# A change to a kernel

A Trainium2 kernel in Tile for eight cores. Each change is traced through the code before it is run; then its result is given, and at the end why.

## The inputs

From the reference program:

~~~python
kernel_name = 'mk_perceiver_d1_seqx_r8_e1b402'
~~~

The reference program's inputs, by name, type and shape, before any split over the cores:

~~~text
x: bfloat16 [4, 128, 128]
ctx_1024: bfloat16 [4, 2048, 128]
fside_BxSxS2_0: bfloat16 [4, 128, 2048]
mask_Bx1x1xS2_ff0: bfloat16 [4, 1, 1, 2048]
L0_xattn_Wq: bfloat16 [4, 128, 16, 64]
L0_xattn_Wk: bfloat16 [4, 128, 16, 64]
L0_xattn_Wv: bfloat16 [4, 128, 16, 64]
L0_xattn_Wo: bfloat16 [4, 16, 64, 128]
L0_xattn_Wth: bfloat16 [4, 1, 32]
L0_xattn_bth: bfloat16 [4, 32]
L0_xattn_Wto: bfloat16 [4, 32, 1]
L0_xattn_bto: bfloat16 [4, 1]
L0_xattn_Wf1: bfloat16 [4, 128, 512]
L0_xattn_bf1: bfloat16 [4, 512]
L0_xattn_Wf2: bfloat16 [4, 512, 128]
L0_xattn_bf2: bfloat16 [4, 128]
L0_attn_Wq: bfloat16 [16, 128, 8]
L0_attn_bq: bfloat16 [16, 8]
L0_attn_Wk: bfloat16 [16, 128, 8]
L0_attn_bk: bfloat16 [16, 8]
L0_attn_Wv: bfloat16 [16, 128, 8]
L0_attn_bv: bfloat16 [16, 8]
L0_attn_Wo: bfloat16 [128, 128]
L0_attn_bo: bfloat16 [128]
L0_ffn_gate_w: bfloat16 [8, 128]
L0_ffn_w1: bfloat16 [8, 128, 512]
L0_ffn_b1: bfloat16 [8, 512]
L0_ffn_w2: bfloat16 [8, 512, 128]
L0_ffn_b2: bfloat16 [8, 128]
~~~

## The kernel

This version passes the check below.

~~~python
import concourse.bass as bass
from concourse import mybir
BF = mybir.dt.bfloat16
F32 = mybir.dt.float32
HF = mybir.dt.float16
I32 = mybir.dt.int32
AF = mybir.ActivationFunctionType
ALU = mybir.AluOpType
AX = mybir.AxisListType
L = 4
NT = 16
G = 2
def input_shard_spec():
    b = ("core_a", "core_b")
    h = ("core_a", "core_b", "hbm")
    return {
        "x": (b, "hbm", None),
        "ctx_1024": (b, None, None),
        "fside_BxSxS2_0": (b, "hbm", None),
        "mask_Bx1x1xS2_ff0": (b, None, None, None),
        "L0_xattn_Wq": (None, None, h, None),
        "L0_xattn_Wk": (None, None, h, None),
        "L0_xattn_Wv": (None, None, h, None),
        "L0_xattn_Wo": (None, h, None, None),
    }
def bc(ap, axis, n):
    a = ap.unsqueeze(axis)
    shape = list(a.shape)
    shape[axis] = n
    return a.to_broadcast(shape)
def kernel(tc, ins, outs):
    nc = tc.nc
    V, S, P, T = nc.vector, nc.scalar, nc.gpsimd, nc.tensor
    out = outs[0]
    ins = {k: v[tuple(slice(None) for _ in v.shape)] for k, v in ins.items()}
    out = out[:, :, :]
    from contextlib import ExitStack
    with ExitStack() as es:
        const = es.enter_context(tc.sbuf_pool(name="const", bufs=1))
        wk = es.enter_context(tc.sbuf_pool(name="wk", bufs=2))
        psS = es.enter_context(tc.psum_pool(name="psS", bufs=2))
        psA = es.enter_context(tc.psum_pool(name="psA", bufs=1))
        psM = es.enter_context(tc.psum_pool(name="psM", bufs=2))
        R_BF1, R_MASK, R_BF2 = 12, 28, 44
        R_BQ, R_BK, R_B1, R_GW, R_BO = 0, 1, 2, 34, 42
        xin = const.tile([128, 128], BF, name="xin")
        rows = const.tile([128, 128], BF, name="rows")
        rows2 = const.tile([128, 128], BF, name="rows2")
        V.memset(rows[:], 0.0)
        V.memset(xin[:], 0.0)
        dbc = const.tile([128, G, 4, 8, 512], BF, name="dbc")
        fs = ins["fside_BxSxS2_0"]
        fnat = wk.tile([128, 2048], BF, tag="mk", name="fnat", bufs=3)
        V.memset(fnat[64:128, :], 0.0)
        def load_dbc(g, ch, n):
            for j in range(4):
                r = 32 * g + 8 * j
                nc.sync.dma_start(
                    out=dbc[32 * j:32 * j + 32, g, ch, 0:n, :],
                    in_=bc(fs[0, r:r + n, 512 * ch:512 * ch + 512], 0, 32))
        for i, n in enumerate(("L0_xattn_Wth", "L0_xattn_bth", "L0_xattn_Wto")):
            src = ins[n].flatten().rearrange("(l k) -> l k", l=4)
            nc.sync.dma_start(out=rows[4 * i:4 * i + 4, :].rearrange("l (j k) -> l j k", j=4),
                              in_=bc(src, 1, 4))
        nc.sync.dma_start(out=fnat[0:64, :], in_=fs[0, :, :])
        S.dma_start(out=rows[R_BF1:R_BF1 + 16, :],
                    in_=ins["L0_xattn_bf1"].flatten().rearrange("(r c) -> r c", c=128))
        S.dma_start(out=rows[R_BF2:R_BF2 + 4, :], in_=ins["L0_xattn_bf2"][:, :])
        S.dma_start(out=xin[0:64, :], in_=ins["x"][0, :, :])
        hw = wk.tile([128, 4, L, 128], BF, tag="mkp", name="hw", bufs=2)
        for i, n in enumerate(("L0_xattn_Wq", "L0_xattn_Wk", "L0_xattn_Wv")):
            nc.sync.dma_start(out=hw[:, i], in_=ins[n].rearrange("l d n h -> d l (n h)"))
        nc.sync.dma_start(out=hw[:, 3], in_=ins["L0_xattn_Wo"].rearrange("l n h d -> (n h) l d"))
        mkb = const.tile([128, NT], BF, name="mkb")
        P.dma_start(out=mkb[:].rearrange("p (c i) -> p c i", i=4),
                    in_=ins["mask_Bx1x1xS2_ff0"].flatten().rearrange("(c p i) -> p c i", p=128, i=4))
        bto = const.tile([128, L], BF, name="bto")
        P.dma_start(out=bto[:], in_=bc(ins["L0_xattn_bto"].flatten(), 0, 128))
        for ch in range(4):
            load_dbc(0, ch, 4)
        ctxn = const.tile([128, NT, 128], BF, name="ctxn")
        nc.sync.dma_start(out=ctxn[:].rearrange("p (c i) d -> p c i d", i=4), in_=ins["ctx_1024"][0].rearrange("(c p i) d -> p c i d", p=128, i=4))
        wf1 = const.tile([128, L, 512], BF, name="wf1")
        wf2 = const.tile([128, L, 4, 128], BF, name="wf2")
        def load_ffn(l):
            nc.sync.dma_start(out=wf1[:, l], in_=ins["L0_xattn_Wf1"][l])
            nc.sync.dma_start(out=wf2[:, l], in_=ins["L0_xattn_Wf2"][l].rearrange("(c p) d -> p c d", p=128))
        load_dbc(1, 0, 4)
        load_dbc(1, 1, 4)
        load_ffn(0)
        load_dbc(1, 2, 4)
        load_dbc(1, 3, 4)
        for l in range(1, L):
            load_ffn(l)
        aw = const.tile([128, 3, 16, 8], BF, name="aw")
        for i, n in enumerate(("L0_attn_Wq", "L0_attn_Wk", "L0_attn_Wv")):
            nc.sync.dma_start(out=aw[:, i], in_=ins[n].rearrange("h d k -> d h k"))
        awo = const.tile([128, 128], BF, name="awo")
        nc.sync.dma_start(out=awo[:], in_=ins["L0_attn_Wo"][:, :])
        abv = const.tile([128, 128], BF, name="abv")
        nc.sync.dma_start(out=abv[:], in_=bc(ins["L0_attn_bv"].flatten(), 0, 128))
        eb2 = const.tile([128, 128], BF, name="eb2")
        P.memset(eb2[:], 0.0)
        P.memset(rows2[:], 0.0)
        nc.sync.dma_start(out=eb2[0:8, :], in_=ins["L0_ffn_b2"][:, :])
        nc.sync.dma_start(out=rows2[R_BQ:R_BQ + 1, :], in_=ins["L0_attn_bq"].flatten().unsqueeze(0))
        nc.sync.dma_start(out=rows2[R_BK:R_BK + 1, :], in_=ins["L0_attn_bk"].flatten().unsqueeze(0))
        nc.sync.dma_start(out=rows2[R_BO:R_BO + 1, :], in_=ins["L0_attn_bo"].flatten().unsqueeze(0))
        nc.sync.dma_start(out=rows2[R_B1:R_B1 + 32, :], in_=ins["L0_ffn_b1"].flatten().rearrange("(r c) -> r c", c=128))
        nc.sync.dma_start(out=rows2[R_GW:R_GW + 8, :], in_=ins["L0_ffn_gate_w"][:, :])
        ones = const.tile([128, 128], F32, name="ones")
        V.memset(ones[:], 1.0)
        idf = const.tile([128, 128], F32, name="idf")
        P.affine_select(out=idf[:], in_=ones[:], pattern=[[-1, 128]], compare_op=ALU.is_equal,
                        fill=0.0, base=0, channel_multiplier=1)
        idb = const.tile([128, 128], BF, name="idb")
        V.tensor_copy(idb[:], idf[:])
        idh = const.tile([128, 128], HF, name="idh")
        V.tensor_copy(idh[:], idf[:])
        blk4 = const.tile([128, 4], F32, name="blk4")
        V.tensor_reduce(out=blk4[:], in_=idf[:].rearrange("p (j k) -> p j k", j=4), axis=AX.X, op=ALU.add)
        hm = const.tile([128, 8], BF, name="hm")
        hmt = const.tile([128, 16], F32, name="hmt")
        V.tensor_reduce(out=hmt[:], in_=idf[:].rearrange("p (j k) -> p j k", j=16), axis=AX.X, op=ALU.add)
        V.tensor_add(out=hm[:], in0=hmt[:, 0:8], in1=hmt[:, 8:16])
        selI = const.tile([128, 64], HF, name="selI")
        V.tensor_add(out=selI[:], in0=idf[:, 0:64], in1=idf[:, 64:128])
        half = const.tile([128, 2], F32, name="half")
        V.memset(half[:, 0:1], 0.5)
        V.memset(half[:, 1:2], -0.5)
        mean = const.tile([128, 128], F32, name="mean")
        V.memset(mean[:], 1.0 / 128)
        cen = const.tile([128, 128], F32, name="cen")
        V.tensor_sub(out=cen[:], in0=idf[:], in1=mean[:])
        def misc(shape, dt):
            return psM.tile(shape, dt, tag="misc", name="misc")
        pc = const.tile([128, 128], F32, name="pc")
        t_ = misc([128, 128], BF)
        T.transpose(t_[:], rows[:], idb[:])
        V.tensor_copy(pc[:], t_[:])
        def small(shape, name):
            return const.tile(shape, F32, name=name)
        w_, b_, c_ = pc[:, 0:4], pc[:, 4:8], pc[:, 8:12]
        rw = small([128, L], "rw")
        V.reciprocal(rw[:], w_)
        tau = small([128, L], "tau")
        V.scalar_tensor_tensor(out=tau[:], in0=b_, scalar=-1.0, in1=rw[:], op0=ALU.mult, op1=ALU.mult)
        V.tensor_scalar(out=tau[:], in0=tau[:], scalar1=3.0e38, scalar2=-3.0e38, op0=ALU.min, op1=ALU.max)
        gt = small([128, L], "gt")
        V.tensor_scalar(out=gt[:], in0=w_, scalar1=0.0, scalar2=None, op0=ALU.is_gt)
        lt = small([128, L], "lt")
        V.tensor_scalar(out=lt[:], in0=w_, scalar1=0.0, scalar2=None, op0=ALU.is_lt)
        sg = small([128, L], "sg")
        V.tensor_sub(out=sg[:], in0=gt[:], in1=lt[:])
        cf = small([128, 2, L], "cf")
        V.tensor_mul(out=cf[:], in0=pc[:, 0:8].rearrange("p (a l) -> p a l", a=2), in1=bc(c_, 1, 2))
        vals = small([128, 2, L], "vals")
        V.tensor_mul(out=vals[:], in0=cf[:], in1=bc(lt[:], 1, 2))
        zb = small([128, L], "zb")
        V.tensor_scalar(out=zb[:], in0=w_, scalar1=0.0, scalar2=None, op0=ALU.is_equal)
        V.tensor_mul(out=zb[:], in0=zb[:], in1=c_)
        rb = small([128, L], "rb")
        V.tensor_scalar_max(rb[:], b_, 0.0)
        V.tensor_mul(out=zb[:], in0=zb[:], in1=rb[:])
        V.tensor_add(out=vals[:, 1], in0=vals[:, 1], in1=zb[:])
        V.tensor_mul(out=cf[:], in0=cf[:], in1=bc(sg[:], 1, 2))
        chi = const.tile([128, 2, L], BF, name="chi")
        V.tensor_copy(chi[:], cf[:])
        clo = small([128, 2, L], "clo")
        V.tensor_sub(out=clo[:], in0=cf[:], in1=chi[:])
        coef = const.tile([128, L, 4, 4], BF, name="coef")
        for a in range(2):
            V.tensor_tensor(out=coef[:, :, 2 * a, :], in0=bc(chi[:, a, :], 2, 4), in1=bc(blk4[:], 1, L), op=ALU.mult)
            V.tensor_tensor(out=coef[:, :, 2 * a + 1, :], in0=bc(clo[:, a, :], 2, 4), in1=bc(blk4[:], 1, L), op=ALU.mult)
        quart = const.tile([128, 128], BF, name="quart")
        V.memset(quart[:], 0.25)
        vh = const.tile([128, 2, 8], BF, name="vh")
        V.tensor_copy(vh[:, 0], vals[:].rearrange("p a l -> p (a l)"))
        V.tensor_sub(out=vh[:, 1], in0=vals[:].rearrange("p a l -> p (a l)"), in1=vh[:, 0])
        off_ = misc([128, 8], F32)
        for a in range(2):
            T.matmul(off_[:], lhsT=quart[:], rhs=vh[:, a], start=(a == 0), stop=(a == 1))
        offs = small([128, 2, L], "offs")
        V.tensor_copy(offs[:], off_[:].rearrange("p (a l) -> p a l", a=2))
        V.tensor_add(out=offs[:, 1], in0=offs[:, 1], in1=bto[:])
        fw = const.tile([128, L, 8, 2, 2, 128], HF, name="fw")
        hT3 = wk.tile([128, L, 3, 128], BF, tag="mkp", name="hT3", bufs=2)
        fm2 = [wk.tile([128, 2, 2, 2, 128], HF, tag="hs", name="fm") for l in range(2)]
        fm = [fm2[l // 2][:, l % 2] for l in range(L)]
        def fuse(l):
            t_ = misc([128, 3, 128], BF)
            for i in range(3):
                T.transpose(t_[:, i], hw[:, i, l], idb[:])
            S.copy(hT3[:, l], t_[:])
            for a in range(2):
                t_ = misc([128, 2, 128], F32)
                r = slice(64 * a, 64 * a + 64)
                T.matmul(t_[:, 0], lhsT=hT3[r, l, 0], rhs=hT3[r, l, 1], start=True, stop=True)
                T.matmul(t_[:, 1], lhsT=hT3[r, l, 2], rhs=hw[r, 3, l], start=True, stop=True)
                S.mul(fm[l][:, 0, a], t_[:, 0], 0.125)
                S.copy(fm[l][:, 1, a], t_[:, 1])
        def gather(layers):
            fwr = [fw[:, l].rearrange("p r a h c -> p r (a h c)") for l in layers]
            with tc.collective(replica_groups=[list(range(8))], shared_outs=fwr, sems=len(layers)) as cc:
                for i, l in enumerate(layers):
                    cc.remote_dma_broadcast_einops(fwr[i], fm[l].rearrange("p a h c -> p (a h c)"),
                                                   remote_sem=cc.sems[i], repeat="R p f -> S p R f")
                for i, l in enumerate(layers):
                    cc.wait_inc(cc.sems[i], 16, acquire=[fwr[i]])
        fuse(0)
        gather([0])
        def spread(g, eng):
            bsel = wk.tile([128, 4, 4, 32], BF, tag="E", name="bsel", bufs=8)
            V.tensor_copy(bsel[:], bc(idf[:, 32 * g:32 * g + 32].rearrange("p (j o q) -> p o q j", o=2, q=4)[:, 1], 3, 32))
            for ch in range(4):
                for f_ in range(4, 8):
                    t_ = psS.tile([128, 512], F32, tag="sp", name="bd")
                    T.matmul(t_[:], lhsT=bsel[:, f_ - 4].rearrange("p j k -> p (j k)"), rhs=fnat[:, 512 * ch:512 * ch + 512],
                             start=True, stop=True)
                    eng[f_ % 2](dbc[:, g, ch, f_, :], t_[:])
        spread(0, (V.tensor_copy, S.copy))
        dT = const.tile([128, NT, 64], BF, name="dT")
        for i in range(0, NT, 8):
            t_ = misc([128, 8, 128], BF)
            for k in range(8):
                c_ = 512 * ((i + k) // 4) + (i + k) % 4
                T.transpose(t_[:, k, :], fnat[:, c_:c_ + 509:4], idb[:])
            V.tensor_copy(dT[:, i:i + 8, :], t_[:, :, 0:64])
        ctxT = const.tile([128, NT, 128], BF, name="ctxT")
        ctxa = const.tile([128, NT, 130], BF, name="ctxa")
        em = const.tile([128, NT], F32, name="em")
        def prep_ctx():
            for i in range(0, NT, 8):
                t_ = misc([128, 8, 128], BF)
                for k in range(8):
                    T.transpose(t_[:, k, :], ctxn[:, i + k, :], idb[:])
                (V.tensor_copy if i else S.copy)(ctxT[:, i:i + 8, :], t_[:])
            S.activation(em[:], mkb[:], AF.Exp)
            P.tensor_tensor(out=ctxa[:, :, 0:128], in0=ctxn[:], in1=bc(em[:], 2, 128), op=ALU.mult)
            V.tensor_copy(ctxa[:, :, 128], em[:])
        xT = const.tile([128, 64], F32, name="xT")
        t_ = misc([128, 128], BF)
        T.transpose(t_[:], xin[:], idb[:])
        V.tensor_copy(xT[:], t_[:, 0:64])
        bf1b = const.tile([128, 16], BF, name="bf1b")
        V.tensor_copy(bf1b[:], pc[:, R_BF1:R_BF1 + 16])
        nb1 = const.tile([128, 16], F32, name="nb1")
        V.tensor_scalar_mul(nb1[:], pc[:, R_BF1:R_BF1 + 16], -1.0)
        c2 = const.tile([128, L], F32, name="c2")
        def prep_c2(l):
            t_ = misc([128, 1], F32)
            for c in range(4):
                T.matmul(t_[:], lhsT=wf2[:, l, c], rhs=bf1b[:, 4 * l + c:4 * l + c + 1], start=(c == 0), stop=(c == 3))
            V.tensor_add(out=c2[:, l:l + 1], in0=t_[:], in1=pc[:, R_BF2 + l:R_BF2 + l + 1])
        xfin = const.tile([128, 64], F32, name="xfin")
        rcp = const.tile([128, L, G, 4], F32, name="rcp")
        okm = const.tile([128, 80], F32, name="okm")
        mcols = mkb[:]
        V.tensor_scalar(out=okm[:, 32:48], in0=mcols, scalar1=-20.0, scalar2=None, op0=ALU.is_ge)
        V.scalar_tensor_tensor(out=okm[:, 48:64], in0=mcols, scalar=20.0, in1=okm[:, 32:48], op0=ALU.is_le, op1=ALU.mult)
        V.scalar_tensor_tensor(out=okm[:, 32:48], in0=mcols, scalar=-1000.0, in1=okm[:, 48:64], op0=ALU.is_le, op1=ALU.add)
        mneg = const.tile([128, L], F32, name="mneg")
        def bias_f(l, g, done):
            for ch in range(4):
                ps = psA.tile([128, 4, 4, 4, 8], F32, tag="mlp", name="mlp", bufs=2)
                for hh in range(2):
                    src = dbc[:, g, ch, 4 * hh:4 * hh + 4, :]
                    mk = wk.tile([128, 4, 512], BF, tag="mk", name="mk", bufs=3)
                    V.tensor_scalar(out=mk[:], in0=src, scalar1=tau[:, l:l + 1], scalar2=None, op0=ALU.is_gt)
                    for fp in range(4):
                        for i in range(4):
                            T.matmul(ps[:, i, :, :, 4 * hh + fp], lhsT=mk[:, fp, i:512:4],
                                     rhs=coef[:, l], start=True, stop=True)
                    yield
                psv = ps[:].rearrange("p i c j f -> p c i (j f)")
                lo = wk.tile([128, 2, 4, 32], F32, tag="lo", name="lo", bufs=2)
                for a in range(2):
                    S.activation(lo[:, a], psv[:, 2 * a + 1], AF.Identity, bias=offs[:, a, l:l + 1])
                ab = wk.tile([128, 2, 4, 32], F32, tag="ab", name="ab", bufs=3)
                V.tensor_tensor(out=ab[:], in0=lo[:], in1=psv[:, 0:4:2], op=ALU.add)
                P.tensor_mul(out=ab[:, 0], in0=ab[:, 0], in1=dT[:, 4 * ch:4 * ch + 4, 32 * g:32 * g + 32])
                first = g == 0 and ch == 0
                f = wk.tile([128, 4, 32], F32, tag="f", name="f", bufs=3)
                if first:
                    mx = wk.tile([128, 1], F32, tag="mx", name="mx")
                    V.tensor_tensor_reduce(out=f[:], in0=ab[:, 0], in1=ab[:, 1], op0=ALU.add, op1=ALU.max,
                                           scale=1.0, scalar=-3.0e38, accum_out=mx[:])
                    mt = misc([128, 128], F32)
                    T.transpose(mt[:], bc(mx[:, 0], 1, 128), idf[:])
                    V.tensor_reduce(out=mneg[:, l:l + 1], in_=mt[:], axis=AX.X, op=ALU.max, negate=True)
                else:
                    P.tensor_tensor(out=f[:], in0=ab[:, 0], in1=ab[:, 1], op=ALU.add)
                done(ch, f)
                yield
        def bias_block(l, g, E):
            def done(ch, f):
                S.activation(E[:, 4 * ch:4 * ch + 4, :], f[:], AF.Exp, bias=mneg[:, l:l + 1])
            yield from bias_f(l, g, done)
        sqp = [const.tile([128, 128], F32, name=f"sqp{i}") for i in range(3)]
        for t in sqp:
            P.memset(t[:], 0.0)
        def norm(x, kind, slot, *dsts):
            n = x.shape[-1]
            pp = misc([128, 256], F32)
            T.matmul(pp[:, 0:n], lhsT=cen[:], rhs=x, start=True, stop=True)
            sq = sqp[slot]
            S.activation(sq[:, 0:n], pp[:, 0:n], AF.Square)
            T.matmul(pp[:, 64:65], lhsT=sq[:], rhs=mean[:, 0:1], start=True, stop=True)
            xc = wk.tile([128, 64], F32, tag="xc", name="xc", bufs=3)
            S.copy(xc[:, 0:n], pp[:, 0:n])
            nr = wk.tile([128, 2], F32, tag="nr", name="nr", bufs=3)
            v, r = nr[:, 0:1], nr[:, 1:2]
            V.tensor_scalar_add(v, pp[:, 64:65], 1e-5 if kind == "ln" else 0.0)
            P.tensor_tensor(out=r, in0=v, in1=half[:, 1:2] if kind == "ln" else half[:, 0:1], op=ALU.pow)
            if kind == "n":
                V.tensor_scalar_add(r, r, 1e-6)
                V.reciprocal(r, r)
            dg = wk.tile([128, 64], F32, tag="dg", name="dg", bufs=3)
            V.tensor_scalar_mul(dg[:, 0:n], idf[:, 0:n], r)
            T.matmul(pp[:, 128:128 + n], lhsT=ones[:], rhs=dg[:, 0:n], start=True, stop=True)
            for d in dsts:
                V.tensor_tensor(out=d, in0=pp[:, 128:128 + n], in1=xc[:, 0:n], op=ALU.mult)
        def head(l, k, h):
            return fw[:, l, h // 2, k, h % 2]
        def queries(l, g, x):
            xn = wk.tile([128, 32], HF, tag=f"xn{g}", name="xn")
            norm(x, "n", g, xn[:])
            qq = misc([128, 16, 32], F32)
            for h in range(16):
                T.matmul(qq[:, h], lhsT=head(l, 0, h), rhs=xn[:], start=True, stop=True)
            qs = wk.tile([128, 512], HF, tag=f"qs{g}", name="qs")
            S.copy(qs[:], qq[:].rearrange("p h f -> p (h f)"))
            return qs
        def pv_step(pv, pt, i, t):
            for b in range(4):
                T.matmul(pv[:, b // 2, (b % 2) * 129:(b % 2) * 129 + 129], lhsT=pt[:, i, b * 128:(b + 1) * 128],
                         rhs=ctxa[:, t, 0:129], start=(t == 0 and b % 2 == 0), stop=(t == NT - 1 and b % 2 == 1),
                         skip_group_check=True)
        def attend(l, g, qs, E, pv):
            for tp in range(NT // 2):
                es_ = wk.tile([128, 2, 512], HF, tag="es", name="es", bufs=3)
                for i in range(2):
                    t = 2 * tp + i
                    sp = psS.tile([128, 512], F32, tag="sp", name="sp")
                    T.matmul(sp[:], lhsT=ctxT[:, t, :], rhs=qs[:], start=True, stop=True)
                    S.activation(es_[:, i, :], sp[:], AF.Exp)
                pt = wk.tile([128, 2, 512], HF, tag="pt", name="pt", bufs=3)
                V.tensor_tensor(out=pt[:].rearrange("p i (h f) -> p i h f", f=32),
                                in0=es_[:].rearrange("p i (h f) -> p i h f", f=32),
                                in1=bc(E[:, 2 * tp:2 * tp + 2, :], 2, 16), op=ALU.mult)
                for i in range(2):
                    pv_step(pv, pt, i, 2 * tp + i)
                yield
        def post(l, g, pv, x, rc):
            pvv = pv[:, :, 0:258].rearrange("p a (b c) -> p a b c", b=2)
            V.reciprocal(rc.rearrange("p (a b) -> p a b", a=2), pvv[:, :, :, 128])
            un = wk.tile([128, 4, 128], HF, tag="un", name="un")
            V.tensor_tensor(out=un[:].rearrange("p (a b) c -> p a b c", a=2), in0=pvv[:, :, :, 0:128],
                            in1=bc(rc.rearrange("p (a b) -> p a b", a=2), 3, 128), op=ALU.mult)
            ut = misc([128, 4, 128], HF)
            for b in range(4):
                T.transpose(ut[:, b, :], un[:, b, :], idh[:])
            uT = wk.tile([128, 512], HF, tag="uT", name="uT")
            S.copy(uT[:], ut[:].rearrange("p b c -> p (b c)"))
            yp = misc([128, 32], F32)
            for h in range(16):
                T.matmul(yp[:], lhsT=head(l, 1, h), rhs=uT[:, 32 * h:32 * h + 32], start=(h == 0), stop=(h == 15))
            x1 = wk.tile([128, 32], F32, tag=f"x{g}", name="x1", bufs=3)
            V.tensor_add(out=x1[:], in0=x, in1=yp[:])
            xn = wk.tile([128, 32], HF, tag=f"xn{g}", name="xn")
            norm(x1[:], "n", g, xn[:])
            hp = misc([128, 4, 32], F32)
            for c in range(4):
                T.matmul(hp[:, c, :], lhsT=wf1[:, l, c * 128:(c + 1) * 128], rhs=xn[:], start=True, stop=True)
            hT = wk.tile([128, 4, 32], HF, tag=f"hT{g}", name="hT")
            V.tensor_tensor(out=hT[:], in0=hp[:], in1=bc(nb1[:, 4 * l:4 * l + 4], 2, 32), op=ALU.max)
            yp = misc([128, 32], F32)
            for c in range(4):
                T.matmul(yp[:], lhsT=wf2[:, l, c], rhs=hT[:, c], start=(c == 0), stop=(c == 3))
            if l == L - 1:
                x2 = xfin[:, 32 * g:32 * g + 32]
            else:
                x2 = wk.tile([128, 32], F32, tag=f"x{g}", name="x2", bufs=3)[:]
            V.scalar_tensor_tensor(out=x2, in0=yp[:], scalar=c2[:, l:l + 1], in1=x1[:], op0=ALU.add, op1=ALU.add)
            return x2
        x0 = const.tile([128, 64], F32, name="x0")
        norm(xT[:], "ln", 2, x0[:])
        Es = [[wk.tile([128, NT, 32], BF, tag="E", name="E", bufs=8) for g in range(G)] for l in range(L)]
        for l in range(1, L):
            fuse(l)
        gather([1, 2, 3])
        prep_ctx()
        for _ in bias_block(0, 0, Es[0][0]):
            pass
        xs = [x0[:, 32 * g:32 * g + 32] for g in range(G)]
        qs = [queries(0, g, xs[g]) for g in range(G)]
        spread(1, (S.copy, V.tensor_copy))
        blocks = [(l, g) for l in range(L) for g in range(G)]
        def fills():
            for l, g in blocks[1:]:
                yield from bias_block(l, g, Es[l][g])
        fill = fills()
        for n, (l, g) in enumerate(blocks):
            pv = psA.tile([128, 2, 512], F32, tag="pv", name="pv")
            for k, _ in enumerate(attend(l, g, qs[g], Es[l][g], pv)):
                for _ in range(2 if n == 0 or k < 4 else 1):
                    next(fill, None)
            if g == 0:
                prep_c2(l)
            xs[g] = post(l, g, pv, xs[g], rcp[:, l, g])
            if l + 1 < L:
                qs[g] = queries(l + 1, g, xs[g])
        for _ in fill:
            pass
        ew1, ew2 = [], []
        for i in range(2):
            t = wk.tile([128, 4, 512], BF, tag="mk", name="ew1", bufs=3)
            nc.sync.dma_start(out=t[:], in_=ins["L0_ffn_w1"][4 * i:4 * i + 4].rearrange("e d f -> d e f"))
            ew1.append(t)
        for i in range(2):
            t = wk.tile([128, 4, 4, 128], BF, tag="mkp", name="ew2", bufs=2)
            for q in range(4):
                nc.sync.dma_start(out=t[:, q], in_=ins["L0_ffn_w2"][4 * i + q].rearrange("(c p) d -> p c d", p=128))
            ew2.append(t)
        mT = const.tile([128, 64], HF, name="mT")
        x1 = const.tile([128, 64], F32, name="x1f")
        norm(xfin[:], "n", 2, x1[:])
        V.tensor_add(out=x1[:], in0=x1[:], in1=xT[:])
        norm(x1[:], "ln", 2, mT[:])
        every = const.tile([128, 8, 64], HF, name="every")
        with tc.collective(replica_groups=[list(range(8))], shared_outs=[every[:]], sems=1) as cc:
            (recv,) = cc.sems
            cc.remote_dma_broadcast_einops(every[:], mT[:], remote_sem=recv, repeat="R p f -> S p R f")
            cc.wait_inc(recv, 16, acquire=[every[:]])
        pid = nc.partition_id()
        pc2 = const.tile([128, 128], F32, name="pc2")
        t_ = misc([128, 128], BF)
        T.transpose(t_[:], rows2[:], idb[:])
        V.tensor_copy(pc2[:], t_[:])
        cmw = const.tile([128, 192], F32, name="cmw")
        P.memset(cmw[:], 0.0)
        for hg in range(2):
            P.affine_select(out=cmw[64 * hg:64 * hg + 64, :], in_=cmw[64 * hg:64 * hg + 64, :], pattern=[[-1, 192]],
                            compare_op=ALU.is_ge, fill=-1e9, base=64, channel_multiplier=1)
        cm = const.tile([128, 128], BF, name="cm")
        V.tensor_copy(cm[:], cmw[:, bass.ds((1 - pid % 2) * 64, 128)])
        QS = const.tile([128, 2, 64], HF, name="QS")
        P.memset(QS[:], 0.0)
        C = const.tile([128, 2, 8, 8], HF, name="C")
        P.memset(C[:], 0.0)
        VV = const.tile([128, 8, 17], HF, name="VV")
        P.memset(VV[:], 1.0)
        xa = const.tile([128, 64], F32, name="xa")
        V.tensor_scalar_add(xa[:], x1[:], pc2[:, R_BO:R_BO + 1])
        awf = aw[:].rearrange("p a h k -> p a (h k)")
        qp = misc([128, 64], F32)
        T.matmul(qp[:], lhsT=awf[:, 0, :], rhs=mT[:], start=True, stop=True)
        isq = float(1.0 / (8.0 ** 0.5))
        for hg in range(2):
            ps_ = slice(64 * hg, 64 * hg + 64)
            V.tensor_scalar(out=QS[ps_, hg, :], in0=qp[ps_, :], scalar1=pc2[ps_, R_BQ:R_BQ + 1], scalar2=isq,
                            op0=ALU.add, op1=ALU.mult)
        kv = const.tile([128, 2, 64], HF, name="kv")
        V.tensor_copy(kv[:], every[:, bass.ds((pid // 2) * 2, 2), :])
        kvf = kv[:].rearrange("p a b -> p (a b)")
        kp = misc([128, 128], F32)
        T.matmul(kp[:], lhsT=awf[:, 1, :], rhs=kvf, start=True, stop=True)
        vp = misc([128, 128], F32)
        T.matmul(vp[:], lhsT=kvf, rhs=awf[:, 2, :], start=True, stop=True)
        kT = const.tile([128, 128], HF, name="kT")
        V.tensor_scalar_add(kT[:], kp[:], pc2[:, R_BK:R_BK + 1])
        KM = const.tile([128, 8, 128], HF, name="KM")
        V.tensor_tensor(out=KM[:], in0=bc(kT[:], 1, 8), in1=bc(hm[:], 2, 128), op=ALU.mult)
        V.tensor_tensor(out=VV[:, :, 0:16].rearrange("p h (g k) -> p g h k", g=2),
                        in0=vp[:].rearrange("p (g h k) -> p g h k", g=2, h=8),
                        in1=abv[:].rearrange("p (g h k) -> p g h k", g=2, h=8), op=ALU.add)
        sc = psA.tile([128, 2, 512], F32, tag="pv", name="sc")
        for a in range(2):
            T.matmul(sc[:, a], lhsT=QS[:].rearrange("p a b -> p (a b)"), rhs=KM[:, 4 * a:4 * a + 4, :].rearrange("p h k -> p (h k)"),
                     start=True, stop=False)
            T.matmul(sc[:, a].rearrange("p (h k) -> p h k", h=4), lhsT=idb[:], rhs=bc(cm[:], 1, 4), start=False, stop=True)
        scv = sc[:].rearrange("p a (h k) -> p (a h) k", h=4)
        nm = const.tile([128, 8], F32, name="nm")
        V.tensor_reduce(out=nm[:], in_=scv, axis=AX.X, op=ALU.max)
        sd = wk.tile([128, 8, 128], F32, tag="mk", name="sd", bufs=3)
        V.tensor_tensor(out=sd[:], in0=scv, in1=bc(nm[:], 2, 128), op=ALU.subtract)
        pr = wk.tile([128, 8, 128], HF, tag="es", name="pr", bufs=3)
        S.activation(pr[:], sd[:], AF.Exp)
        pT_ = misc([128, 8, 128], HF)
        for h in range(8):
            T.transpose(pT_[:, h, :], pr[:, h, :], idh[:])
        pT = wk.tile([128, 8, 128], HF, tag="pt", name="pT", bufs=3)
        V.tensor_copy(pT[:, 0:4], pT_[:, 0:4])
        S.copy(pT[:, 4:8], pT_[:, 4:8])
        ov = misc([128, 8, 17], F32)
        for h in range(8):
            T.matmul(ov[:, h, :], lhsT=pT[:, h, :], rhs=VV[:, h, :], start=True, stop=True)
        rcs = const.tile([128, 8], F32, name="rcs")
        V.reciprocal(rcs[:], ov[:, :, 16])
        for hg in range(2):
            ps_ = slice(64 * hg, 64 * hg + 64)
            V.tensor_tensor(out=C[ps_, hg], in0=ov[ps_, :, 8 * hg:8 * hg + 8], in1=bc(rcs[ps_, :], 2, 8), op=ALU.mult)
        cT = misc([128, 64], F32)
        T.matmul(cT[:], lhsT=C[:].rearrange("p a h k -> p (a h k)"), rhs=selI[:], start=True, stop=True)
        cTs = const.tile([128, 64], HF, name="cTs")
        V.tensor_copy(cTs[:], cT[:])
        ap_ = misc([128, 64], F32)
        T.matmul(ap_[:], lhsT=awo[:], rhs=cTs[:], start=True, stop=True)
        x2 = const.tile([128, 64], F32, name="x2f")
        V.tensor_add(out=x2[:], in0=xa[:], in1=ap_[:])
        xmb = const.tile([128, 64], HF, name="xmb")
        xmT = const.tile([128, 128], F32, name="xmT")
        P.memset(xmT[:], 0.0)
        norm(x2[:], "ln", 2, xmb[:], xmT[:, 0:64])
        x2r = const.tile([64, 128], F32, name="x2r")
        t_ = misc([64, 128], F32)
        T.transpose(t_[:], x2[:], idf[:])
        S.copy(x2r[:], t_[:])
        gp = misc([128, 8], F32)
        T.matmul(gp[:], lhsT=xmT[:], rhs=pc2[:, R_GW:R_GW + 8], start=True, stop=True)
        gl = const.tile([64, 8], F32, name="gl")
        V.tensor_copy(gl[:], gp[0:64, :])
        g8 = const.tile([64, 8], F32, name="g8")
        V.max(out=g8[:], in_=gl[:])
        g2 = const.tile([64, 8], F32, name="g2")
        P.memset(g2[:], -3.0e38)
        V.tensor_copy(g2[:, 0:2], g8[:, 0:2])
        gr = const.tile([64, 8], F32, name="gr")
        V.match_replace(out=gr[:], in_to_replace=g2[:], in_values=gl[:], imm_value=-3.2e38)
        ge = const.tile([64, 8], F32, name="ge")
        ng = const.tile([64, 1], F32, name="ng")
        V.tensor_scalar_mul(ng[:], g8[:, 0:1], -1.0)
        gs = const.tile([64, 1], F32, name="gs")
        S.activation(ge[:], gl[:], AF.Exp, bias=ng[:], accum_out=gs[:])
        V.reciprocal(gs[:], gs[:])
        sel = const.tile([64, 8], F32, name="sel")
        V.tensor_tensor(out=sel[:], in0=gr[:], in1=gl[:], op=ALU.not_equal)
        cw = const.tile([128, 128], F32, name="cw")
        P.memset(cw[:], 0.0)
        V.scalar_tensor_tensor(out=cw[0:64, 0:8], in0=ge[:], scalar=gs[:], in1=sel[:], op0=ALU.mult, op1=ALU.mult)
        cwh = const.tile([64, 8], F32, name="cwh")
        V.tensor_scalar_mul(cwh[:], cw[0:64, 0:8], 0.5)
        ct = misc([128, 128], F32)
        T.transpose(ct[:], cw[:], idf[:])
        cwT = const.tile([128, 128], BF, name="cwT")
        V.tensor_copy(cwT[:], ct[:])
        bp = misc([128, 128], F32)
        T.matmul(bp[:], lhsT=cwT[:], rhs=eb2[:], start=True, stop=True)
        acc = wk.tile([64, 128], F32, tag="acc", name="acc")
        V.tensor_add(out=acc[:], in0=x2r[:], in1=bp[0:64, :])
        for e2 in range(4):
            hp = psS.tile([128, 8, 64], F32, tag="sp", name="hp")
            for k in range(8):
                e, c = 2 * e2 + k // 4, k % 4
                T.matmul(hp[:, k, :], lhsT=ew1[e // 4][:, e % 4, c * 128:(c + 1) * 128], rhs=xmb[:], start=True, stop=True)
            hb = wk.tile([128, 8, 64], F32, tag="es", name="hb2", bufs=3)
            V.tensor_tensor(out=hb[:], in0=hp[:], in1=bc(pc2[:, R_B1 + 8 * e2:R_B1 + 8 * e2 + 8], 2, 64), op=ALU.add)
            th = wk.tile([128, 8, 64], F32, tag="pt", name="th", bufs=3)
            S.activation(th[:], hb[:], AF.Tanh, scale=0.5)
            hs = wk.tile([128, 8, 128], HF, tag="hs", name="hs")
            P.memset(hs[:, :, 64:128], 0.0)
            V.scalar_tensor_tensor(out=hs[:, :, 0:64], in0=th[:], scalar=1.0, in1=hb[:], op0=ALU.add, op1=ALU.mult)
            for q in range(2):
                e = 2 * e2 + q
                yp = misc([128, 128], F32)
                for c in range(4):
                    T.matmul(yp[:], lhsT=hs[:, 4 * q + c, :], rhs=ew2[e // 4][:, e % 4, c, :], start=(c == 0), stop=(c == 3))
                a2 = wk.tile([64, 128], BF if e == 7 else F32, tag="accf" if e == 7 else "acc", name="acc2")
                V.scalar_tensor_tensor(out=a2[:], in0=yp[0:64, :], scalar=cwh[:, e:e + 1], in1=acc[:], op0=ALU.mult, op1=ALU.add)
                acc = a2
        ev2 = const.tile([64, 8, 128], BF, name="ev2")
        with tc.collective(replica_groups=[list(range(8))], shared_outs=[ev2[:]], sems=1) as cc:
            (recv,) = cc.sems
            cc.remote_dma_broadcast_einops(ev2[:], acc[:], remote_sem=recv, repeat="R p f -> S p R f")
            cc.wait_inc(recv, 16, acquire=[ev2[:]])
        nc.sync.dma_start(out=out.rearrange("b s d -> (b s) d").rearrange("(r p) f -> p r f", r=8), in_=ev2[:])
~~~

## The check

Each version is built for the chip and then run in the instruction-level simulator with its race detector on. The run must end, and the outputs must be finite and agree with the reference within bounds. A version can fail by a data race, a semaphore race, a deadlock, NaN or inf, wrong values, a read of memory that it has not written, or a refusal by the build. The simulator fills memory that was never written with NaN and refuses most reads of bytes that still belong to an earlier tile. Tile gives a tile its slot at its first write; tiles of one tag take their slots in the order in which the code first writes them, while other ready work may be reordered; a deadlock over slots is found when the kernel is built.

## Change 1, to the kernel above

~~~diff
--- before.py
+++ after.py
@@ -260,7 +260,7 @@
         V.scalar_tensor_tensor(out=okm[:, 48:64], in0=mcols, scalar=20.0, in1=okm[:, 32:48], op0=ALU.is_le, op1=ALU.mult)
         V.scalar_tensor_tensor(out=okm[:, 32:48], in0=mcols, scalar=-1000.0, in1=okm[:, 48:64], op0=ALU.is_le, op1=ALU.add)
         mneg = const.tile([128, L], F32, name="mneg")
-        def bias_f(l, g, done):
+        def bias_f(l, g, done, shift=True):
             for ch in range(4):
                 ps = psA.tile([128, 4, 4, 4, 8], F32, tag="mlp", name="mlp", bufs=2)
                 for hh in range(2):
@@ -279,7 +279,7 @@
                 ab = wk.tile([128, 2, 4, 32], F32, tag="ab", name="ab", bufs=3)
                 V.tensor_tensor(out=ab[:], in0=lo[:], in1=psv[:, 0:4:2], op=ALU.add)
                 P.tensor_mul(out=ab[:, 0], in0=ab[:, 0], in1=dT[:, 4 * ch:4 * ch + 4, 32 * g:32 * g + 32])
-                first = g == 0 and ch == 0
+                first = shift and g == 0 and ch == 0
                 f = wk.tile([128, 4, 32], F32, tag="f", name="f", bufs=3)
                 if first:
                     mx = wk.tile([128, 1], F32, tag="mx", name="mx")
@@ -422,16 +422,6 @@
             for q in range(4):
                 nc.sync.dma_start(out=t[:, q], in_=ins["L0_ffn_w2"][4 * i + q].rearrange("(c p) d -> p c d", p=128))
             ew2.append(t)
-        mT = const.tile([128, 64], HF, name="mT")
-        x1 = const.tile([128, 64], F32, name="x1f")
-        norm(xfin[:], "n", 2, x1[:])
-        V.tensor_add(out=x1[:], in0=x1[:], in1=xT[:])
-        norm(x1[:], "ln", 2, mT[:])
-        every = const.tile([128, 8, 64], HF, name="every")
-        with tc.collective(replica_groups=[list(range(8))], shared_outs=[every[:]], sems=1) as cc:
-            (recv,) = cc.sems
-            cc.remote_dma_broadcast_einops(every[:], mT[:], remote_sem=recv, repeat="R p f -> S p R f")
-            cc.wait_inc(recv, 16, acquire=[every[:]])
         pid = nc.partition_id()
         pc2 = const.tile([128, 128], F32, name="pc2")
         t_ = misc([128, 128], BF)
@@ -450,6 +440,70 @@
         P.memset(C[:], 0.0)
         VV = const.tile([128, 8, 17], HF, name="VV")
         P.memset(VV[:], 1.0)
+        rcf = rcp[:].rearrange("p l g b -> p (l g b)")
+        V.tensor_scalar(out=okm[:, 48:80], in0=rcf, scalar1=10.0, scalar2=None, op0=ALU.is_le)
+        V.scalar_tensor_tensor(out=okm[:, 0:32], in0=rcf, scalar=1e-30, in1=okm[:, 48:80], op0=ALU.is_ge, op1=ALU.mult)
+        cnt = const.tile([128, 1], F32, name="cnt")
+        V.tensor_reduce(out=cnt[:], in_=okm[:, 0:48], axis=AX.X, op=ALU.add)
+        t_ = misc([128, 1], F32)
+        T.matmul(t_[:], lhsT=ones[:], rhs=cnt[:], start=True, stop=True)
+        flag = const.tile([128, 1], I32, name="flag")
+        V.tensor_scalar(out=flag[:], in0=t_[:], scalar1=128.0 * 48 - 0.5, scalar2=None, op0=ALU.is_lt)
+        def careful():
+            V.tensor_copy(ctxa[:, :, 0:128], ctxn[:])
+            V.memset(ctxa[:, :, 128:129], 1.0)
+            xx = [x0[:, 32 * g:32 * g + 32] for g in range(G)]
+            rc2 = const.tile([128, 4], F32, name="rc2")
+            for l, g in blocks:
+                q = queries(l, g, xx[g])
+                F = wk.tile([128, NT, 32], F32, tag="es", name="F", bufs=3)
+                def done(ch, f):
+                    V.tensor_tensor(out=F[:, 4 * ch:4 * ch + 4, :], in0=f[:], in1=bc(mkb[:, 4 * ch:4 * ch + 4], 2, 32), op=ALU.add)
+                for _ in bias_f(l, g, done, False):
+                    pass
+                def logits(t, dst):
+                    sp = psS.tile([128, 512], F32, tag="sp", name="sp")
+                    T.matmul(sp[:], lhsT=ctxT[:, t, :], rhs=q[:], start=True, stop=True)
+                    V.tensor_tensor(out=dst[:].rearrange("p (h f) -> p h f", f=32), in0=sp[:].rearrange("p (h f) -> p h f", f=32),
+                                    in1=bc(F[:, t, :], 1, 16), op=ALU.add)
+                m = wk.tile([128, 512], F32, tag="pt", name="m", bufs=3)
+                logits(0, m)
+                for t in range(1, NT):
+                    z = wk.tile([128, 512], F32, tag="es", name="z", bufs=3)
+                    logits(t, z)
+                    V.tensor_max(m[:], m[:], z[:])
+                mt = misc([128, 4, 128], F32)
+                for b in range(4):
+                    T.transpose(mt[:, b], m[:, 128 * b:128 * b + 128], idf[:])
+                mc = wk.tile([128, 4], F32, tag="mx", name="mc")
+                V.tensor_reduce(out=mc[:], in_=mt[:], axis=AX.X, op=ALU.max)
+                mt = misc([128, 4, 128], F32)
+                for b in range(4):
+                    T.transpose(mt[:, b], bc(mc[:, b], 1, 128), idf[:])
+                mr = wk.tile([128, 512], F32, tag="pt", name="mr", bufs=3)
+                V.tensor_copy(mr[:], mt[:].rearrange("p b c -> p (b c)"))
+                pv = psA.tile([128, 2, 512], F32, tag="pv", name="pv")
+                for t in range(NT):
+                    z = wk.tile([128, 512], F32, tag="es", name="z", bufs=3)
+                    logits(t, z)
+                    V.tensor_sub(out=z[:], in0=z[:], in1=mr[:])
+                    pt = wk.tile([128, 1, 512], HF, tag="pt", name="pt", bufs=3)
+                    S.activation(pt[:, 0], z[:], AF.Exp)
+                    pv_step(pv, pt, 0, t)
+                xx[g] = post(l, g, pv, xx[g], rc2[:])
+        bad = nc.values_load(flag[0:1, 0:1], min_val=0, max_val=1)
+        with tc.If(bad > 0):
+            careful()
+        mT = const.tile([128, 64], HF, name="mT")
+        x1 = const.tile([128, 64], F32, name="x1f")
+        norm(xfin[:], "n", 2, x1[:])
+        V.tensor_add(out=x1[:], in0=x1[:], in1=xT[:])
+        norm(x1[:], "ln", 2, mT[:])
+        every = const.tile([128, 8, 64], HF, name="every")
+        with tc.collective(replica_groups=[list(range(8))], shared_outs=[every[:]], sems=1) as cc:
+            (recv,) = cc.sems
+            cc.remote_dma_broadcast_einops(every[:], mT[:], remote_sem=recv, repeat="R p f -> S p R f")
+            cc.wait_inc(recv, 16, acquire=[every[:]])
         xa = const.tile([128, 64], F32, name="xa")
         V.tensor_scalar_add(xa[:], x1[:], pc2[:, R_BO:R_BO + 1])
         awf = aw[:].rearrange("p a h k -> p a (h k)")
~~~

### Trace

1. Hunks in order.
 - `bias_f` gains `shift=True`.
 - `first = shift and g == 0 and ch == 0` changes which form of `f` runs.
 - The block `mT`, `x1f`, the norms and the `every` collective leaves its place after the `ew2` loads.
 - Added after `VV`: writes to `okm[:, 48:80]` and `okm[:, 0:32]`, new const tiles `cnt` and `flag`, one `misc` PSUM tile, and `careful()`, which uses tags `es`, `pt`, `mx`, `mk`, `lo`, `ab`, `f`, `sp`, `mlp`, `pv`, `misc`, `xn`, `xc`, `nr`, `dg`, `qs`, `x`, `un`, `uT`, `hT` and rewrites `ctxa` and `xfin`.
 - Then `values_load`, `tc.If(bad > 0)`, and the moved block.

2. `shift`. The old caller is `bias_f(l, g, done)`, so `shift` is True and the main path is unchanged: for g=0, ch=0 `mneg[:, l:l+1]` is written. In `careful` the call is `bias_f(l, g, done, False)`: every chunk takes `P.tensor_tensor(out=f[:], ...)`, whose operands `ab[:, 0]`, `ab[:, 1]` and `f` are SBUF, legal for GpSimd. That path never reads `mneg`.

3. Are all inputs of the flag written? `rcf` spans L*G*4 = 32 columns of `rcp`. `post(l, g, pv, xs[g], rcp[:, l, g])` runs for 8 blocks and its `V.reciprocal(rc...)` fills 4 columns each, so all 32 are written. `okm` has 80 columns: 48:80 is 32 wide and 0:32 is 32 wide. Columns 32:48 hold the mask test from the earlier `scalar_tensor_tensor`, and 48:64 was only its temporary, read before the new overwrite. The reduce reads `okm[:, 0:48]`, all written.

4. Does the flag count correctly? Each column is 1 when `1e-30 <= r <= 10`. The mask column is (-20 <= m <= 20) plus (m <= -1000), 0 or 1. Per partition the full count is 48, and `ones` as lhsT sums 128 partitions: 6144. The threshold is 128*48 - 0.5 = 6143.5, so `is_lt` gives 0 when all is well and 1 after one miss. The sums are exact in fp32. `cnt` is F32. `flag` is I32 in SBUF, written by VectorE from one PSUM operand. `values_load(flag[0:1, 0:1], min_val=0, max_val=1)` fits the values 0 and 1.

5. The moved block. Who reads `x1`, `mT` and `every` between the old and new place? The skipped lines are `pc2`, `cmw`, `cm`, `QS`, `C` and `VV`; none name them. First readers are `xa` (`x1`), `qp` (`mT`) and `kv` (`every`), all after the new place. The collective's only wait, `cc.wait_inc(recv, 16, acquire=[every[:]])`, moves with it. The collective sits outside the `If`, so every core enters it whichever way its own flag goes.

6. Is `xfin` ordered against the `If`? `post` with l=3 writes `xfin` inside it; `norm(xfin[:], ...)` follows. Both are tracked accesses of one tile, and the `If` is scheduled as a unit. When it is skipped, `xfin` keeps the main path's values, so nothing reads an unwritten byte.

7. Tag `es`, bufs=3: can `F` starve `z`? `F` is written by `done` in four chunks and read until the last `logits(15, z)`. It holds slot A. In the max loop z1 takes B, z2 takes C, and z3 needs B, which is free after `V.tensor_max` of z1. Slots come from a free pool, so `F` staying in A does not block B. In the second loop z0..z15 alternate likewise; z15 is followed by the next block's `F` once A is released. Sizes: F is 16*32*4 = 2048 B, `z` is 2048 B, `es_` 2*512*2 = 2048 B. No growth.

8. Tag `pt`, bufs=3: `m` (2048 B) is live until the four transposes. `mr` takes a second slot and stays through t=15. The `pt` tiles, 1024 B in a 2048 B slot, rotate through the other two: `pv_step(pv, pt, 0, t)` frees each. The next block's `m` finds a slot when the last `pt` ends. No cycle.

9. Tag `mk`, bufs=3: two `ew1` tiles are already written and live past the `If`, so one slot remains. `bias_f` needs one `mk` at a time: write, 16 matmuls, release; the second `hh` waits on the first. That serializes but does not lock. The starting code likewise keeps `fnat` in one `mk` slot while `bias_block(0, 0, ...)` is written ahead of `spread(1, ...)`. `mkp` holds `ew2` in both slots and `careful` never asks for it.

10. Tag `x{g}`, bufs=3: `post` uses the old x2, x1 and the new x2, of which at most two are live at once. At l=3 the result goes to `xfin`. For l=0, `xx[g]` is `x0`, a const tile. `qs{g}` and `xn{g}` have two slots each with one or two live.

11. PSUM: `sp` 2 banks, `mlp` 2, `pv` 2, `misc` 2, total 8 as before. New `mt` is 4*128*4 = 2048 B, one bank; `logits` outputs 512 fp32, one bank. In `pv_step`, start is set at t=0 for b=0 and b=2: one clear per bank, and the second 129-column group falls on cleared bits and overwrites. This is the idiom the Trainium skill's PSUM page allows for two groups in one bank with disjoint columns.

12. Operands of `careful`. `logits` adds PSUM `sp` and SBUF `F`, one PSUM input. The first transposes give `mt[c, b, p] = m[p, 128b+c]`, the reduce over X gives `mc[c, b]`, and the second transposes of `bc(mc[:, b], 1, 128)` spread it over the partitions, so `mr[p, 128b+c]` is that column's maximum. The logits then have maximum 0, so the HF exp stays at most 1. `ctxa` becomes raw `ctxn` with ones in column 128, matching the mask now being added in `F`. The sum is at least 1. `mc` grows tag `mx` from 4 to 16 bytes.

13. SBUF growth: `cnt` and `flag` 4 B each, `rc2` 16 B, before padding; a few hundred bytes at most. Names `cnt`, `flag` and `rc2` are new, and `okm` was already there. `pid` is still used after the `If` in `kv`, and nothing in `careful` writes it.

14. Weighing: the count is right, every byte read is written first, and the fallback agrees with the main arithmetic if entered. The riskiest access is `F` held in `es` while `z` rotates, with `mr` and `ew1` held the same way; the `bufs=3` lines leave at least one free slot in each tag. What remains is the builder's handling of a large `If`, whose lines are not printed. The forecast is a pass.

Verdict before the run: it passes the check (chance of passing: 80 in 100).

### Result

The version deadlocked.

~~~text
concourse.bass_interp.DeadlockException: Deadlock detected!
Tile hs_8570 (needed by I-8571, InstMemset from kernel.py::615) is waiting for a slot of tag 'hs' (without tag= or offset=, a tile's tag is its name) of pool 'wk' (bufs=2); all of that tag's slots are held by hs_8510, hs_8540.
Tile mk_3994 (needed by I-3953, BassTileConditionalBlock from kernel.py::495) is waiting for a slot of tag 'mk' (without tag= or offset=, a tile's tag is its name) of pool 'wk' (bufs=3); only 2 of that tag's slots are held (by ew1_3890, ew1_3892), but this control-flow block can't start until as many are free as its body uses.
If the tiles on a line above must be live at the same time, raise bufs= for their tag or give some of them another tag.
Core 0, ins I-8350, InstMatmult from kernel.py::305 deadlocked waiting for instruction I-8346, InstTensorScalarPtr from kernel.py::384 to complete in instruction I-8350
Core 0, ins I-8350, InstMatmult from kernel.py::305 deadlocked waiting for instruction I-7798, InstTensorScalarPtr from kernel.py::384 to complete in instruction I-8350
Core 0, ins I-8350, InstMatmult from kernel.py::305 deadlocked waiting for instruction I-8342, InstMatmult from kernel.py::379 to start in instruction I-8350
Core 0, ins I-8351, InstActivation from kernel.py::307 deadlocked waiting for instruction I-8350, InstMatmult from kernel.py::305 to complete in instruction I-8351
Core 0, ins I-8351, InstActivation from kernel.py::307 deadlocked waiting for instruction I-8342, InstMatmult from kernel.py::379 to start in instruction I-8351
Core 0, ins I-8352, InstMatmult from kernel.py::308 deadlocked waiting for instruction I-8351, InstActivation from kernel.py::307 to complete in instruction I-8352
Core 0, ins I-8352, InstMatmult from kernel.py::308 deadlocked waiting for instruction I-8342, InstMatmult from kernel.py::379 to start in instruction I-8352
[cut]
~~~

## Trying a fix

The `mk` line names the fault: `ew1_3890` and `ew1_3892` hold two of three slots, and conditional block I-3953 cannot start until as many are free as its body uses. One is free. `bias_f` writes eight `mk` tiles per call and `careful()` calls it eight times, so the body likely counts all three. The `ew1` tiles are last read by the expert matmuls, which need `xmb`, hence `xfin` after the `If`: a cycle. Step 9 weighed one rotating slot, not the block's entry count. The waiting `hs` memset is likely a consequence; the instruction list is cut. The change's `with tc.If(bad > 0):` behind the `ew1` loads set it off. The block needs `mk` empty at entry, so load `ew1` after it here. `ew2` holds `mkp`, which the body never uses.

~~~diff
--- before.py
+++ after.py
@@ -415,8 +415,4 @@
         ew1, ew2 = [], []
         for i in range(2):
-            t = wk.tile([128, 4, 512], BF, tag="mk", name="ew1", bufs=3)
-            nc.sync.dma_start(out=t[:], in_=ins["L0_ffn_w1"][4 * i:4 * i + 4].rearrange("e d f -> d e f"))
-            ew1.append(t)
-        for i in range(2):
             t = wk.tile([128, 4, 4, 128], BF, tag="mkp", name="ew2", bufs=2)
             for q in range(4):
@@ -495,4 +491,8 @@
         with tc.If(bad > 0):
             careful()
+        for i in range(2):
+            t = wk.tile([128, 4, 512], BF, tag="mk", name="ew1", bufs=3)
+            nc.sync.dma_start(out=t[:], in_=ins["L0_ffn_w1"][4 * i:4 * i + 4].rearrange("e d f -> d e f"))
+            ew1.append(t)
         mT = const.tile([128, 64], HF, name="mT")
         x1 = const.tile([128, 64], F32, name="x1f")
~~~

All earlier `mk` tiles are read before the `If`, so three slots can be free at its entry. Afterwards the two `ew1` tiles and then `sd` fill the three slots in the same order as in the passing kernel. No tile grows. No other tag that the body uses in `wk` or the PSUM pools has a tile that is written before the block and read after it. The remaining risk is a second fault inside the body or in its register load, hidden by this deadlock. A pass is likely. Chance of passing: 85 in 100.

The patched version passed the check.

The pass confirms that loading `ew1` after the `If` breaks the cycle; the patched version was not run on a chip. The patch cures the fault for the check and keeps the whole change. It gives up starting the `ew1` loads ahead of the block. "The block needs `mk` empty at entry" is more than is shown: the message proves that one free slot is too few, and whether two or three are needed is not printed.

## Why change 1 failed

The deciding rule comes from the message: a control-flow block is scheduled as a unit and cannot start until a tag has as many free slots as its body uses, where straight code asks for one slot at a time. The kernel before the change was protected because no `If` stood between the `ew1` writes and the expert matmuls that read them.

On a chip. The build stops while the instructions are being ordered, so no program exists and nothing reaches a chip.

The trace in hindsight. Step 9 found the right place and closed it wrongly: "`bias_f` needs one `mk` at a time" and "That serializes but does not lock". It assumed that slots inside the `If` are handed out one by one, as in straight code, and supported this with `fnat`, which stands in no `If`.

Step 6 had already said that the `If` "is scheduled as a unit". Set beside two `ew1` tiles read only after the join, that made the question whether all the slots the body uses are free when the block starts. `for hh in range(2)` writes a new `mk` tile each time, so the body uses several of them and one free slot was no safe answer.

Step 14 repeated the error by taking "at least one free slot in each tag" as enough, and passed the remaining doubt to unprinted builder lines, though the held tag and its late readers were printed. The counts in steps 3, 4 and 11 stand.

To carry over. When a `tc.If` is put between the write and the last read of a tile whose tag the body also uses, check that the slots left free cover all that the body uses, since the block starts as a unit. If the tile's readers depend on the block, too few free slots is a cycle; write the tile after the block where it is first needed there.
